# A change to a kernel

A Trainium2 kernel in raw Bass. Each change is traced through the code before it is run; then its result is given, and at the end why.

## The inputs

From the reference program:

~~~python
kernel_name = 'mk_macaron_d2_jaxref_r8_04b47e'
~~~

The reference program's inputs, by name, type and shape:

~~~text
L0_attn_x: float32 [8, 1024, 128]
L0_attn_W_in: float32 [128, 512]
L0_attn_conv_w: float32 [256, 1, 4]
L0_attn_W_x: float32 [256, 32]
L0_attn_W_dt: float32 [16, 256]
L0_attn_b_dt: float32 [256]
L0_attn_W_Bp: float32 [16, 256]
L0_attn_D_param: float32 [256]
L0_attn_W_out: float32 [256, 128]
L0_ffn_ln_w: float32 [128]
L0_ffn_Wg: float32 [128, 8]
L0_ffn_bg: float32 [8]
L0_ffn_W1a: float32 [8, 128, 512]
L0_ffn_b1a: float32 [8, 512]
L0_ffn_W1b: float32 [8, 128, 512]
L0_ffn_b1b: float32 [8, 512]
L0_ffn_W2: float32 [8, 512, 128]
L0_ffn_b2: float32 [8, 128]
L1_attn_in_proj_w: float32 [512, 128]
L1_attn_conv_w: float32 [256, 1, 4]
L1_attn_conv_b: float32 [256]
L1_attn_x_proj_w: float32 [192, 64]
L1_attn_dt_proj_w: float32 [256, 16]
L1_attn_dt_proj_b: float32 [256]
L1_attn_A_log: float32 [256, 16]
L1_attn_Dskip: float32 [256]
L1_attn_out_proj_w: float32 [128, 256]
L1_ffn_router_w: float32 [8, 128]
L1_ffn_w1: float32 [8, 128, 512]
L1_ffn_w2: float32 [8, 512, 128]
~~~

## The kernel

This version passes the check below. Parts that the changes do not touch are left out, as marked.

~~~python
import numpy as np
import concourse.bass as bass
from concourse import mybir
from contextlib import ExitStack, contextmanager
F32 = mybir.dt.float32
BF16 = mybir.dt.bfloat16
I32 = mybir.dt.int32
ALU = mybir.AluOpType
ACT = mybir.ActivationFunctionType
AX = mybir.AxisListType
P = 128
D = 128
SEQS = 8
SEQ = 1024
# ... lines 15 to 23 left out
LN_EPS = 1e-5
RMS_EPS = float(np.finfo(np.float32).eps)
GRP = 4
NG = NT // GRP
INNER = 256
HALVES = INNER // P
CONV = 4
def wait(eng, sem, value):
    if isinstance(value, int) and value <= 0:
        return
    eng.wait_ge(sem, value)
# ... lines 35 to 46 left out
def at(t, size=1):
    return slice(t * size, (t + 1) * size) if isinstance(t, int) else bass.ds(t * size, size)
# ... lines 49 to 59 left out
    before = nc.snapshot_sems()
# ... lines 61 to 108 left out
def row_statistics(nc, c, tag, mean, rstd, rms, loads):
    with ExitStack() as ctx:
        stats = ctx.enter_context(nc.sbuf_tensor(f"{tag}_stats", [P, NT, 6], F32))
        var = ctx.enter_context(nc.sbuf_tensor(f"{tag}_var", [P, NT], F32))
        dif = ctx.enter_context(nc.sbuf_tensor(f"{tag}_dif", [P, NT], F32))
# ... lines 114 to 143 left out
def moe(nc, c, tag, gated, w, gather):
# ... lines 145 to 148 left out
    with ExitStack() as ctx:
        def sb(name, shape, dt=F32):
            return ctx.enter_context(nc.sbuf_tensor(f"{tag}_{name}", shape, dt))
        def sem(name):
            return nc.alloc_semaphore(f"{tag}_{name}")
        packs = sb("packs", [P, E, PACK])
        gate_w = sb("gate_w", [D, E])
        rstd = sb("rstd", [P, NT])
        mean = sb("mean", [P, NT])
        weight, get_i = c.weight, c.get_i
# ... lines 159 to 179 left out
        with ExitStack() as rc:
            def rsb(name, shape, dt=F32):
                return rc.enter_context(nc.sbuf_tensor(f"{tag}_{name}", shape, dt))
# ... lines 183 to 203 left out
            keep = rsb("keep", [P, NT])
# ... lines 205 to 218 left out
            def rsem(name):
                return nc.alloc_semaphore(f"{tag}_{name}")
# ... lines 221 to 375 left out
                def turn(g, slot):
                    pe.wait_ge(xs_ready, g * GRP + GRP)
                    wait(pe, copied, g - 1)
                    for k in range(GRP):
                        ins = nc.tensor.transpose(tps[slot % 2][:, at(k, P)], xs[:, slot, k, :], c.ident[:, :])
                    ins.then_inc(transposed, 1)
# ... lines 382 to 475 left out
        with ExitStack() as rc:
            def rsb(name, shape, dt=F32):
                return rc.enter_context(nc.sbuf_tensor(f"{tag}_{name}", shape, dt))
            def bank(name):
                return rc.enter_context(nc.psum_tensor(f"{tag}_{name}", [P, 2, BLK], F32))
            def rsem(name):
                return nc.alloc_semaphore(f"{tag}_{name}")
            rows = rsb("rows", [P, 2, 2, D])
# ... lines 484 to 506 left out
            y_ready = rsem("y_ready")
# ... lines 508 to 527 left out
                def turn(b, slot):
                    pe.wait_ge(rows_loaded[slot], fills(b) * 32 + 32)
                    wait(pe, rowsT_ready, b)
                    for r in range(2):
                        ins = nc.tensor.transpose(T_ps[:, r, 0:P], rows[:, slot, r, :], c.ident[:, :])
                    ins.then_inc(rows_used, 1)
# ... lines 534 to 679 left out
        with ExitStack() as rc:
# ... lines 681 to 701 left out
            def _(dve):
                def fill(g, slot):
                    wait(dve, gathered[slot], (g // 2) * per)
                    for k in range(2):
                        nc.vector.tensor_copy(stage_i[:, slot, k, :], get_i[k][:, at(g, GRP)]).then_inc(index_staged, 1)
                def add(g, slot, last=False):
# ... lines 708 to 710 left out
                    for k in range(2):
# ... lines 712 to 716 left out
                        if k == 0:
                            dve.wait_ge(added, g * 2 * GRP + GRP)
# ... lines 719 to 726 left out
class Combined:
    TILES = SEQ // P
    LINKS = 7
    def __init__(self, nc, c, tag, sb, got):
        self.nc, self.c, self.got = nc, c, got
        self.mean = sb("mean", [P, NT])
        self.rstd = sb("rstd", [P, NT])
        self.index = sb("got_index", [P, 2, self.TILES], I32)
        self.stats = sb("stats", [P, self.TILES, 6])
# ... lines 736 to 738 left out
        def sem(name):
            return nc.alloc_semaphore(f"{tag}_{name}")
        self.index_staged, self.begun, self.gathered = sem("index_staged"), sem("get_begun"), sem("gathered")
        self.added, self.stat_step, self.link_step = sem("added"), sem("stat_step"), sem("stat_link")
        self.var_ready, self.root_ready, self.summed = sem("var_ready"), sem("root_ready"), sem("summed")
    def gather(self, pool, s):
        nc, n = self.nc, self.TILES
        wait(pool, self.added, s * 2 * n)
        for k in range(2):
            nc.gpsimd.tensor_copy(self.index[:, k, :], self.c.get_i[k][:, at(s, n)]).then_inc(self.index_staged, 1)
        pool.wait_ge(self.index_staged, s * 2 + 2)
        pool.sem_inc(self.begun, 1)
        for j in range(n):
            for k in range(2):
                pool.indirect_dma_start(self.got[:, k, j, :], None, self.c.rows_out,
                                        bass.IndirectOffsetOnAxis(self.index[:, k, j:j + 1], 0)
                                        ).then_inc(self.gathered, 16)
# ... lines 756 to 758 left out
    def add(self, dve, s):
        nc, c, n = self.nc, self.c, self.TILES
        dve.wait_ge(self.gathered, s * (2 * n * 16) + 2 * n * 16)
        for k in range(2):
            for j in range(n):
                t = s * n + j
                nc.vector.scalar_tensor_tensor(
                    out=c.x[:, at(t), :], in0=self.got[:, k, j, :].unsqueeze(1), scalar=c.weight[k][:, at(t)],
                    in1=c.x[:, at(t), :], op0=ALU.mult, op1=ALU.add).then_inc(self.added, 1)
            dve.wait_ge(self.added, s * 2 * n + (k + 1) * n)
        dve.sem_inc(self.summed, 1)
        for j in range(n):
            nc.vector.bn_stats(self.stats[:, j:j + 1, :], c.x[:, at(s * n + j), :]).then_inc(self.stat_step, 1)
        dve.wait_ge(self.stat_step, s * n + n)
        stats, dif, var, mean = self.stats, self.dif[:, :], self.var[:, :], self.mean[:, at(s, n)]
# ... lines 774 to 776 left out
        self.link(dve, s, 3, nc.vector.tensor_scalar(dif, dif, 0.25, LN_EPS, ALU.mult, ALU.add))
        nc.vector.scalar_tensor_tensor(out=var, in0=var, scalar=1.0 / D, in1=dif,
                                       op0=ALU.mult, op1=ALU.add).then_inc(self.var_ready, 1)
        self.link(dve, s, 4, nc.vector.tensor_tensor(mean, stats[:, :, 1], stats[:, :, 4], ALU.add))
        self.link(dve, s, 5, nc.vector.tensor_scalar(mean, mean, 0.5, None, ALU.mult))
    def take_root(self, act, s):
        act.wait_ge(self.var_ready, s + 1)
        self.nc.scalar.activation(self.root[:, :], self.var[:, :], ACT.Sqrt).then_inc(self.root_ready, 1)
    def invert(self, dve, s):
        dve.wait_ge(self.root_ready, s + 1)
        self.link(dve, s, 6, self.nc.vector.reciprocal(self.rstd[:, at(s, self.TILES)], self.root[:, :]))
# ... lines 788 to 812 stand in the diff
        z = [sb(f"z{i}", [P, HALVES, SEQ]) for i in range(2)]
        xp = sb("xp", [PAIR, SEQ])
# ... lines 815 to 924 stand in the diff
                    use = Use("out", s, g)
                    use.fill(pe)
                    for j in range(GRP):
                        for h in range(HALVES):
# ... lines 929 to 1055 stand in the diff
                    nc.vector.tensor_tensor_scan(y[:, h, :], keep[:, h, :], ub[:, h, :], 0.0,
# ... lines 1057 to 1090 stand in the diff
    TILES = SEQ // P
    ALLN = HALVES * NS
    PAIR = 2 * NS
    RING = 3
    STEPS = SEQS * ALLN
    with ExitStack() as ctx:
        def sb(name, shape, dt=F32):
            return ctx.enter_context(nc.sbuf_tensor(f"{tag}_{name}", shape, dt))
        def sem(name):
            return nc.alloc_semaphore(f"{tag}_{name}")
        def ps(name, width):
            return ctx.enter_context(nc.psum_tensor(f"{tag}_{name}", [P, width], F32))
        bc_rows = nc.dram_tensor(f"{tag}_bc_rows", [2, HALVES, 2, 2, NS, SEQ], F32, kind="Internal").ap()
        w_z = sb("w_z", [D, INNER])
        w_conv = sb("w_conv", [D, CONV, INNER])
        w_out = sb("w_out", [P, HALVES, D])
        w_xd = sb("w_xd", [P, HALVES, 3, 2, NS])
        w_dt = sb("w_dt", [PAIR, HALVES, P])
        d_skip = sb("d_skip", [P, HALVES])
        dt_b = sb("dt_b", [P, HALVES])
# ... lines 1111 to 1113 left out
        got = sb("got", [P, 2, TILES, D])
        index = sb("index", [P, 2, TILES], I32)
        stats = sb("stats", [P, TILES, 6])
        moments = sb("moments", [P, TILES, 2])
        rstd = sb("rstd", [P, TILES])
        spread = sb("spread", [P, TILES])
        minus_half = sb("minus_half", [P, TILES])
        shift = sb("shift", [P, TILES])
        xn = sb("xn", [P, TILES, D])
        xnT = sb("xnT", [D, CONV - 1 + SEQ])
# ... lines 1124 to 1131 left out
        taps = e[:, :, :].rearrange("p h t -> p (h t)")[:, 0:CONV * INNER].rearrange("p (k i) -> p k i", k=CONV)
# ... lines 1133 to 1139 left out
        banks = [ps(f"bank{i}", 512) for i in range(2)]
        loaded, cleared, conv_taps, decay_ready = sem("loaded"), sem("cleared"), sem("conv_taps"), sem("decay_ready")
        index_staged, gathered, added, stat_done = sem("index_staged"), sem("gathered"), sem("added"), sem("stat_done")
        moments_done, norm_step, xn_ready, abs_done = sem("moments_done"), sem("norm_step"), sem("xn_ready"), sem("abs_done")
        spread_ready, u_ready, z_ready = sem("spread_ready"), sem("u_ready"), sem("z_ready")
        bc_stored, soft_act, soft_pool = sem("bc_stored"), sem("soft_act"), sem("soft_pool")
        B_loaded = [sem(f"B_loaded{i}") for i in range(RING)]
        C_loaded = [sem(f"C_loaded{i}") for i in range(RING)]
        dA_ready, dBu_ready, scanned, prod_ready = sem("dA_ready"), sem("dBu_ready"), sem("scanned"), sem("prod_ready")
        prod_used, y_ready, y_gated = sem("prod_used"), sem("y_ready"), sem("y_gated")
        full = [sem(f"bank{i}_full") for i in range(2)]
        free = [sem(f"bank{i}_free") for i in range(2)]
        order = []
# ... lines 1153 to 1164 left out
        place = {key: i for i, key in enumerate(order)}
        class Use:
# ... lines 1167 to 1170 left out
            def fill(self, eng):
                wait(eng, self.free, self.before)
            def read(self, eng):
                eng.wait_ge(self.full, self.before + 1)
            def taken(self, eng):
                eng.wait_ge(self.free, self.before + 1)
        def windows(step, slot, step_last=False):
# ... lines 1178 to 1186 left out
        LOADS = 16 * (4 + 4 + 2 * 2 * HALVES)
        block = ctx.enter_context(nc.Block())
        @block.sync
        def _(sp):
            def load(dst, src, **kw):
                sp.dma_start(dst, src, **kw).then_inc(loaded, 16)
# ... lines 1193 to 1256 left out
            def gather(t, i):
                k, j = i // TILES, i % TILES
                if t > 0:
                    Use("sum", t - 1, 3).read(pool)
                pool.indirect_dma_start(got[:, k, j, :], None, c.rows_out,
                                        bass.IndirectOffsetOnAxis(index[:, k, j:j + 1], 0)).then_inc(gathered, 16)
            def take_root(t):
                pool.wait_ge(spread_ready, t * 2 + 2)
                nc.gpsimd.tensor_tensor(rstd[:, :], spread[:, :], minus_half[:, :], ALU.pow).then_inc(norm_step, 1)
                pool.wait_ge(norm_step, t * 2 + 1)
                nc.gpsimd.tensor_tensor(shift[:, :], shift[:, :], rstd[:, :], ALU.mult).then_inc(norm_step, 1)
# ... lines 1268 to 1284 left out
            def gate(s, h):
                pool.wait_ge(y_ready, s * HALVES + h + 1)
                pool.wait_ge(z_ready, s + 1)
                nc.gpsimd.tensor_tensor(y[:, h, :], y[:, h, :], z[:, h, :], ALU.mult).then_inc(y_gated, 1)
# ... lines 1289 to 1351 left out
            def turn_rows(t, g):
                use = Use("turned", t, g)
                pe.wait_ge(xn_ready, t * TILES + (g + 1) * GRP)
                use.fill(pe)
                for k in range(GRP):
                    ins = nc.tensor.transpose(use.ps[:, at(k, P)], xn[:, g * GRP + k, :], c.ident[:, :])
                ins.then_inc(use.full, 1)
# ... lines 1359 to 1426 left out
            def normalise(t):
                act.wait_ge(norm_step, t * 2 + 2)
                if t > 0:
                    Use("turned", t - 1, 1).read(act)
                for j in range(TILES):
                    nc.scalar.activation(xn[:, j:j + 1, :], c.x[:, at(t * TILES + j), :], ACT.Identity,
                                         scale=rstd[:, j:j + 1], bias=shift[:, j:j + 1]).then_inc(xn_ready, 1)
            def rows_turned(t, g):
                use = Use("turned", t, g)
                use.read(act)
                nc.scalar.copy(xnT[:, CONV - 1 + g * 512:CONV - 1 + (g + 1) * 512], use.ps[:, :]).then_inc(use.free, 1)
            def convolved(t, k):
                use = Use("conv", t, k)
                use.read(act)
                wait(act, y_ready, (t - 1) * HALVES)
                nc.scalar.activation(u[t % 2][:, k // HC, at(k % HC, 512)], use.ps[:, :], ACT.Identity,
                                     bias=conv_b[:, k // HC:k // HC + 1]).then_inc(use.free, 1)
# ... lines 1444 to 1528 left out
        def _(dve):
# ... lines 1530 to 1538 left out
            def statistics(t):
                dve.wait_ge(added, (t + 1) * 4)
                for j in range(TILES):
                    nc.vector.bn_stats(stats[:, j:j + 1, :], c.x[:, at(t * TILES + j), :]).then_inc(stat_done, 1)
# ... lines 1543 to 1550 left out
            def add_out(s, g):
                use = Use("out", s, g)
                use.read(dve)
                rows = at(s * 2 + g, GRP)
                nc.vector.tensor_tensor(c.x[:, rows, :], c.x[:, rows, :],
                                        use.ps[:, :].rearrange("p (j d) -> p j d", j=GRP), ALU.add).then_inc(use.free, 1)
# ... lines 1557 to 1563 left out
            def step(q):
# ... lines 1565 to 1567 left out
                nc.vector.tensor_tensor_scan(dA[q % 2][:, :], dA[q % 2][:, :], dBu[q % RING][:, :], 0.0,
                                             ALU.mult, ALU.add).then_inc(scanned, 1)
                if n == 0 and q > 0:
                    finish((q - 1) // ALLN, half_of(q - 1)[0])
                dve.wait_ge(scanned, q + 1)
# ... lines 1573 to 1588 left out
            dve.wait_ge(loaded, LOADS)
            for tap in range(CONV):
                nc.vector.tensor_tensor(w_conv[:, tap, :], w_u, taps[:, tap, :], ALU.mult).then_inc(conv_taps, 1)
            windows(step, slot)
def store_result(nc, c, out):
    with ExitStack() as ctx:
# ... lines 1595 to 1598 left out
        def _(sp):
            for q in range(4):
                sp.dma_start(o_v[:, at(q, NT // 4), :], c.x[:, at(q, NT // 4), :]).then_inc(stored, 16)
            sp.wait_ge(stored, 64)
def program(nc, a, out, stages=range(6)):
    with ExitStack() as ctx:
        def sb(name, shape, dt=F32):
            return ctx.enter_context(nc.sbuf_tensor(name, shape, dt))
        c = Core()
        c.x = sb("x_res", [P, NT, D])
        c.ident = sb("ident", [P, P])
        c.before = sb("before", [P, P], BF16)
        c.ones_bf = sb("ones_bf", [P, P], BF16)
        c.ones_f = sb("ones_f", [P, NT])
        c.weight = [sb(f"weight{k}", [P, NT]) for k in range(2)]
        c.get_i = [sb(f"get{k}", [P, NT], I32) for k in range(2)]
# ... lines 1615 to 1617 left out
        c.low = sb("low", [P, P])
# ... lines 1619 to 1621 left out
        c.rows_out = nc.dram_tensor("rows_out", [ROWS, D], F32, kind="Internal").ap()
        load_and_constants(nc, c, a["L0_attn_x"])
        def moe0(tag, gather):
# ... lines 1625 to 1628 left out
                 "b1a": a["L0_ffn_b1a"], "b1b": a["L0_ffn_b1b"], "b2": a["L0_ffn_b2"],
                 "n_loads": 2 + FC + 2 * FC + 1}
            moe(nc, c, tag, True, w, gather)
        def moe1(tag, gather):
            w = {"gate": a["L1_ffn_router_w"].rearrange("e d -> d e"),
                 "up": [(a["L1_ffn_w1"].rearrange("e d f -> d e f"), 0, F)],
                 "down": [a["L1_ffn_w2"][:, at(k, P), :].rearrange("e f d -> f e d") for k in range(FC)],
                 "n_loads": 1 + FC}
# ... lines 1637 to 1643 stand in the diff
            selective_scan(nc, c, tag, {
                "w_in": a["in_proj_T"], "w_out": a["out_proj_T"], "taps": a["conv_taps"],
                "conv_b": a["L1_attn_conv_b"], "d_skip": a["L1_attn_Dskip"], "dt_b": a["L1_attn_dt_proj_b"],
                "a_log": a["L1_attn_A_log"], "w_x": a["x_proj_T"], "w_dt": a["dt_proj_T"]})
        steps = [lambda: moe0("m0", False), lambda: scan0("s0"), lambda: moe0("m1", True),
                 lambda: moe1("m2", False), lambda: scan1("s1"), lambda: moe1("m3", True)]
        for s in stages:
            with layer_semaphores(nc):
                steps[s]()
        store_result(nc, c, out)
def laid_out(inputs):
    a = {k: np.ascontiguousarray(v) for k, v in inputs.items()}
    def by_turns(v):
        return np.ascontiguousarray(v.reshape(-1, HALVES, 2, P // 2, v.shape[-1]).transpose(0, 1, 3, 2, 4)).reshape(v.shape)
    a["in_proj_T"] = np.ascontiguousarray(by_turns(a["L1_attn_in_proj_w"]).T)
    a["out_proj_T"] = by_turns(np.ascontiguousarray(a["L1_attn_out_proj_w"].T))
    for name in ("L1_attn_conv_b", "L1_attn_Dskip", "L1_attn_dt_proj_b"):
# ... lines 1661 to 1670 stand in the diff
    import concourse.bacc as bacc
    from concourse.bass_utils import run_bass_kernel_spmd
    nc = bacc.Bacc("TRN2", target_bir_lowering=False, num_devices=1)
    arrays = laid_out(inputs)
    aps = {k: nc.dram_tensor(f"in_{k}", v.shape, mybir.dt.from_np(v.dtype), kind="ExternalInput").ap()
           for k, v in arrays.items()}
    out = nc.dram_tensor("out_x", (SEQS, SEQ, D), F32, kind="ExternalOutput").ap()
    program(nc, aps, out)
    r = run_bass_kernel_spmd(nc, [{f"in_{k}": v for k, v in arrays.items()}], core_ids=[0])
    return r.results[0]["out_x"]
~~~

## The check

Each version is built for the chip and then run in the instruction-level simulator with its race detector on. The run must end, and the outputs must be finite and agree with the reference within bounds. A version can fail by a data race, a semaphore race, a deadlock, NaN or inf, wrong values, a read of memory that it has not written, or a refusal by the build. The simulator fills memory that was never written with NaN and refuses most reads of bytes that still belong to an earlier tile. The race detector takes semaphore waits and drains, with what follows from them, as order. Queue order serves between TensorE's matmuls and transposes, except in the row-tile case below; on another engine it does not order a compute instruction's write after an earlier compute instruction's read, whatever the distance. It also counts as data races, when nothing orders them, two engines on one PSUM bank and 32-partition quadrant, reads included; two matmuls from different row tiles of one tiling mode into one bank and quadrant; and two Pool instructions in which different Q7 cores both read or both write the same 16 partitions, the cores being counted from each operand's start partition. A wait on an engine's compute instruction covers its earlier compute instructions. Most reads of SBUF or PSUM bytes last written under another tensor's name are refused, padding included.

## Change 1, to the kernel above

~~~diff
--- before.py
+++ after.py
@@ -788,25 +788,36 @@
 def gated_scan(nc, c, tag, w):
     NS = 16
     HC = SEQ // 512
+    TILES = SEQ // P
     PAIR = 2 * NS
+    BANKS = 8
+    ON_PE = (0,)
+    ON_DVE = tuple(m for m in range(HALVES) if m not in ON_PE)
     with ExitStack() as ctx:
         def sb(name, shape, dt=F32):
             return ctx.enter_context(nc.sbuf_tensor(f"{tag}_{name}", shape, dt))
         def sem(name):
             return nc.alloc_semaphore(f"{tag}_{name}")
-        got = sb("got", [P, 2, SEQ // P, D])
-        combined = Combined(nc, c, tag, sb, got)
-        mean, rstd = combined.mean, combined.rstd
         w_in = sb("w_in", [D, 2 * INNER])
+        w_conv = sb("w_conv", [D, CONV, INNER])
+        tap_rows = sb("tap_rows", [D, CONV, INNER])
+        taps = sb("taps", [P, HALVES, CONV])
         w_out = sb("w_out", [P, HALVES, D])
         w_x = sb("w_x", [P, HALVES, PAIR])
         w_dt = sb("w_dt", [PAIR, INNER])
         w_b = sb("w_b", [PAIR, INNER])
-        taps = sb("taps", [P, HALVES, CONV])
         d_skip = sb("d_skip", [P, HALVES])
         dt_b = sb("dt_b", [P, HALVES])
-        xn = sb("xn", [P, SEQ // P, D])
-        xnT = sb("xnT", [D, SEQ])
+        minus_half = sb("minus_half", [P, TILES])
+        got = sb("got", [P, 2, TILES, D])
+        index = sb("index", [P, 2, TILES], I32)
+        stats = sb("stats", [P, TILES, 6])
+        moments = sb("moments", [P, TILES, 2])
+        spread = sb("spread", [P, TILES])
+        rstd = sb("rstd", [P, TILES])
+        shift = sb("shift", [P, TILES])
+        xn = sb("xn", [P, TILES, D])
+        xnT = sb("xnT", [D, CONV - 1 + SEQ])
         xpad = sb("xpad", [P, HALVES, CONV - 1 + SEQ])
         conv = sb("conv", [P, HALVES, SEQ])
         u = [sb(f"u{i}", [P, HALVES, SEQ]) for i in range(2)]
@@ -815,110 +826,99 @@
         keep = sb("keep", [P, HALVES, SEQ])
         ub = sb("ub", [P, HALVES, SEQ])
         y = sb("y", [P, HALVES, SEQ])
-        loaded, cleared = sem("loaded"), sem("cleared")
-        xn_ready, xpad_ready, conv_step, conv_ready = sem("xn_ready"), sem("xpad_ready"), sem("conv_step"), sem("conv_ready")
-        u_ready, exp_ready, log_ready, soft_step = sem("u_ready"), sem("exp_ready"), sem("log_ready"), sem("soft_step")
-        scanned, y_ready, y_gated = sem("scanned"), sem("y_ready"), sem("y_gated")
-        ROLES = {"turned": (1, 2), "proj": (2, 4 * HC), "low": (1, HC), "wide": (2, 2 * HALVES * HC), "out": (2, 2)}
-        ps = {r: [ctx.enter_context(nc.psum_tensor(f"{tag}_{r}{i}", [P, 512], F32)) for i in range(n)]
-              for r, (n, _) in ROLES.items()}
-        full = {r: [sem(f"{r}{i}_full") for i in range(n)] for r, (n, _) in ROLES.items()}
-        free = {r: [sem(f"{r}{i}_free") for i in range(n)] for r, (n, _) in ROLES.items()}
+        banks = [ctx.enter_context(nc.psum_tensor(f"{tag}_bank{i}", [P, 512], F32)) for i in range(BANKS)]
+        full = [sem(f"bank{i}_full") for i in range(BANKS)]
+        free = [sem(f"bank{i}_free") for i in range(BANKS)]
+        loaded, cleared, conv_taps = sem("loaded"), sem("cleared"), sem("conv_taps")
+        index_staged, gathered, added, stat_done = sem("index_staged"), sem("gathered"), sem("added"), sem("stat_done")
+        moments_done, spread_ready, norm_step, xn_ready = (
+            sem("moments_done"), sem("spread_ready"), sem("norm_step"), sem("xn_ready"))
+        xpad_ready, conv_step, u_ready = sem("xpad_ready"), sem("conv_step"), sem("u_ready")
+        exp_ready, log_ready, clamped, scanned = sem("exp_ready"), sem("log_ready"), sem("clamped"), sem("scanned")
+        y_ready, y_gated = sem("y_ready"), sem("y_gated")
+        def has(s):
+            return 0 <= s < SEQS
+        order = []
+        for v in range(-3, SEQS + 1):
+            for s, uses in ((v - 1, (("out", 2),)), (v + 1, (("in", HALVES * HC), ("z", HALVES * HC))), (v + 2, (("turned", 2),)),
+                            (v + 3, (("sum", 4),)), (v + 1, (("low", HC), ("wide", 2 * HALVES * HC)))):
+                if has(s):
+                    order += [(role, s, k) for role, n in uses for k in range(n)]
+        place = {key: i for i, key in enumerate(order)}
         class Use:
             def __init__(self, role, s, k):
-                n, uses = ROLES[role]
-                self.before = s * (uses // n) + k // n
-                self.ps, self.full, self.free = ps[role][k % n], full[role][k % n], free[role][k % n]
-            def fill(self, pe):
-                wait(pe, self.free, self.before)
+                i = place[role, s, k]
+                self.before = i // BANKS
+                self.ps, self.full, self.free = banks[i % BANKS], full[i % BANKS], free[i % BANKS]
+            def fill(self, eng):
+                wait(eng, self.free, self.before)
             def read(self, eng):
                 eng.wait_ge(self.full, self.before + 1)
             def taken(self, eng):
                 eng.wait_ge(self.free, self.before + 1)
-        def turns(eng, turn):
-            turn(0, 0, True, False)
-            turn(1, 1, False, False)
-            with eng.Fori(1, (SEQS - 2) // 2) as i:
-                turn(i * 2, 0, False, False)
-                turn(i * 2 + 1, 1, False, False)
-            turn(SEQS - 2, 0, False, False)
-            turn(SEQS - 1, 1, False, True)
-        def has(s):
-            return not isinstance(s, int) or s < SEQS
+        in_order = [(m, cc) for m in ON_DVE + ON_PE for cc in range(HC)]
+        LOADS = 10 * 16
         block = ctx.enter_context(nc.Block())
-        LOADS = 8 * 16
         @block.sync
         def _(sp):
             def load(dst, src, **kw):
                 sp.dma_start(dst, src, **kw).then_inc(loaded, 16)
             load(w_in[:, :], w["w_in"])
+            load(tap_rows[:, :, :], w["taps"].rearrange("(a k) i -> a k i", a=1).to_broadcast([P, CONV, INNER]))
+            load(taps[:, :, :], w["taps"].rearrange("k (h p) -> p h k", p=P), allow_slow_non_contiguous=True)
             load(w_out[:, :, :], w["w_out"].rearrange("(h p) d -> p h d", p=P))
-            load(taps[:, :, :], w["conv_w"].rearrange("(h p) o k -> p h (o k)", p=P))
             load(d_skip[:, :], w["d_skip"].rearrange("(h p) -> p h", p=P), allow_slow_non_contiguous=True)
             load(dt_b[:, :], w["dt_b"].rearrange("(h p) -> p h", p=P), allow_slow_non_contiguous=True)
-            load(w_x[:, :, :], w["w_x"].rearrange("(h p) r -> p h r", p=P))
-            sp.wait_ge(cleared, 3)
+            load(w_x[:, 0, :], w["w_x"][0:P, :])
+            load(w_x[:, 1, :], w["w_x"][P:2 * P, :])
+            sp.wait_ge(cleared, 5)
             load(w_dt[0:NS, :], w["w_dt"])
             load(w_b[NS:PAIR, :], w["w_b"])
+            sp.wait_ge(loaded, LOADS)
         @block.gpsimd
         def _(pool):
             nc.gpsimd.memset(xpad[:, :, 0:CONV - 1], 0.0).then_inc(cleared, 1)
+            nc.gpsimd.memset(xnT[:, 0:CONV - 1], 0.0).then_inc(cleared, 1)
+            nc.gpsimd.memset(minus_half[:, :], -0.5).then_inc(cleared, 1)
             nc.gpsimd.memset(w_b[:, :], 0.0).then_inc(cleared, 1)
             nc.gpsimd.memset(w_dt[:, :], 0.0).then_inc(cleared, 1)
-            def gate(s, slot):
-                for h in range(HALVES):
-                    pool.wait_ge(y_ready, s * HALVES + h + 1)
-                    if h == 0:
-                        for k in range(2 * HC, 4 * HC):
-                            Use("proj", s, k).taken(pool)
-                    nc.gpsimd.tensor_tensor(y[:, h, :], y[:, h, :], z[slot][:, h, :], ALU.mult).then_inc(y_gated, 1)
-            def turn(s, slot, first, last):
-                if not first:
-                    gate(s - 1, 1 - slot)
-                if has(s + 2):
-                    combined.gather(pool, s + 2)
-            combined.gather(pool, 0)
-            combined.gather(pool, 1)
-            turns(pool, turn)
-            gate(SEQS - 1, 1)
+            def gather(t, part):
+                if part == 0:
+                    wait(pool, gathered, t * 2 * TILES * 16)
+                    for k in range(2):
+                        nc.gpsimd.tensor_copy(index[:, k, :], c.get_i[k][:, at(t, TILES)]).then_inc(index_staged, 1)
+                    pool.wait_ge(index_staged, t * 2 + 2)
+                    if t > 0:
+                        for k in range(4):
+                            Use("sum", t - 1, k).read(pool)
+                for j in range(2 * part, 2 * part + 2):
+                    for k in range(2):
+                        pool.indirect_dma_start(got[:, k, j, :], None, c.rows_out,
+                                                bass.IndirectOffsetOnAxis(index[:, k, j:j + 1], 0)).then_inc(gathered, 16)
+            def take_root(t):
+                pool.wait_ge(spread_ready, t * 2 + 2)
+                nc.gpsimd.tensor_tensor(rstd[:, :], spread[:, :], minus_half[:, :], ALU.pow).then_inc(norm_step, 1)
+                pool.wait_ge(norm_step, t * 2 + 1)
+                nc.gpsimd.tensor_tensor(shift[:, :], shift[:, :], rstd[:, :], ALU.mult).then_inc(norm_step, 1)
+            def gate(s, h):
+                pool.wait_ge(y_ready, s * HALVES + h + 1)
+                for k in range(HALVES * HC):
+                    Use("z", s, k).taken(pool)
+                nc.gpsimd.tensor_tensor(y[:, h, :], y[:, h, :], z[s % 2][:, h, :], ALU.mult).then_inc(y_gated, 1)
+            pool.wait_ge(cleared, 5)
+            for v in range(-3, SEQS + 1):
+                for part in range(4):
+                    if has(v + 3):
+                        gather(v + 3, part)
+                    if has(v + 2) and part == 0:
+                        take_root(v + 2)
+                    if has(v) and part >= 2:
+                        gate(v, part - 2)
         @block.tensor
         def _(pe):
             pe.wait_ge(loaded, LOADS)
-            def turn_rows(s):
-                for g in range(2):
-                    pe.wait_ge(xn_ready, s * 8 + (g + 1) * GRP)
-                    use = Use("turned", s, g)
-                    use.fill(pe)
-                    for k in range(GRP):
-                        ins = nc.tensor.transpose(use.ps[:, at(k, P)], xn[:, g * GRP + k, :], c.ident[:, :])
-                    ins.then_inc(use.full, 1)
-            def project_in(s):
-                Use("turned", s, 1).taken(pe)
-                for m in range(2 * HALVES):
-                    for cc in range(HC):
-                        use = Use("proj", s, m * HC + cc)
-                        use.fill(pe)
-                        nc.tensor.matmul(use.ps[:, :], w_in[:, at(m, P)], xnT[:, at(cc, 512)],
-                                         start=True, stop=True).then_inc(use.full, 1)
-            def middle(s, slot):
-                pe.wait_ge(u_ready, s * HALVES + HALVES)
-                for cc in range(HC):
-                    use = Use("low", s, cc)
-                    use.fill(pe)
-                    for h in range(HALVES):
-                        ins = nc.tensor.matmul(use.ps[0:PAIR, :], w_x[:, h, :], u[slot][:, h, at(cc, 512)],
-                                               start=(h == 0), stop=(h == HALVES - 1))
-                    ins.then_inc(use.full, 1)
-                Use("low", s, HC - 1).taken(pe)
-                k = 0
-                for wt in (w_dt, w_b):
-                    for h in range(HALVES):
-                        for cc in range(HC):
-                            use = Use("wide", s, k)
-                            k += 1
-                            use.fill(pe)
-                            nc.tensor.matmul(use.ps[:, :], wt[:, at(h, P)], xp[:, at(cc, 512)],
-                                             start=True, stop=True).then_inc(use.full, 1)
+            pe.wait_ge(cleared, 5)
+            pe.wait_ge(conv_taps, CONV)
             def project_out(s):
                 pe.wait_ge(y_gated, s * HALVES + HALVES)
                 for g in range(2):
@@ -929,127 +929,188 @@
                             ins = nc.tensor.matmul(use.ps[:, at(j, P)], y[:, h, at(g * GRP + j, P)], w_out[:, h, :],
                                                    start=(h == 0), stop=(h == HALVES - 1))
                     ins.then_inc(use.full, 1)
-            def turn(s, slot, first, last):
-                if not last:
-                    turn_rows(s + 1)
-                middle(s, slot)
-                if not last:
-                    project_in(s + 1)
-                if not first:
-                    project_out(s - 1)
-            turn_rows(0)
-            project_in(0)
-            turns(pe, turn)
-            project_out(SEQS - 1)
+            def project_in(t):
+                for g in range(2):
+                    Use("turned", t, g).taken(pe)
+                for k, (m, cc) in enumerate(in_order):
+                    use = Use("in", t, k)
+                    use.fill(pe)
+                    if m in ON_PE:
+                        for tap in range(CONV):
+                            ins = nc.tensor.matmul(use.ps[:, :], w_conv[:, tap, at(m, P)],
+                                                   xnT[:, cc * 512 + tap:cc * 512 + tap + 512],
+                                                   start=(tap == 0), stop=(tap == CONV - 1))
+                    else:
+                        ins = nc.tensor.matmul(use.ps[:, :], w_in[:, at(m, P)],
+                                               xnT[:, CONV - 1 + cc * 512:CONV - 1 + (cc + 1) * 512], start=True, stop=True)
+                    ins.then_inc(use.full, 1)
+                for k in range(HALVES * HC):
+                    use = Use("z", t, k)
+                    use.fill(pe)
+                    nc.tensor.matmul(use.ps[:, :], w_in[:, at(HALVES + k // HC, P)],
+                                     xnT[:, CONV - 1 + k % HC * 512:CONV - 1 + (k % HC + 1) * 512],
+                                     start=True, stop=True).then_inc(use.full, 1)
+            def turn_rows(t):
+                for g in range(2):
+                    use = Use("turned", t, g)
+                    pe.wait_ge(xn_ready, t * TILES + (g + 1) * GRP)
+                    use.fill(pe)
+                    for k in range(GRP):
+                        ins = nc.tensor.transpose(use.ps[:, at(k, P)], xn[:, g * GRP + k, :], c.ident[:, :])
+                    ins.then_inc(use.full, 1)
+            def project_low(t):
+                pe.wait_ge(u_ready, t * HALVES + HALVES)
+                for cc in range(HC):
+                    use = Use("low", t, cc)
+                    use.fill(pe)
+                    for h in range(HALVES):
+                        ins = nc.tensor.matmul(use.ps[0:PAIR, :], w_x[:, h, :], u[t % 2][:, h, at(cc, 512)],
+                                               start=(h == 0), stop=(h == HALVES - 1))
+                    ins.then_inc(use.full, 1)
+            def project_wide(t):
+                for cc in range(HC):
+                    Use("low", t, cc).taken(pe)
+                for k in range(2 * HALVES * HC):
+                    use = Use("wide", t, k)
+                    use.fill(pe)
+                    nc.tensor.matmul(use.ps[:, :], (w_dt, w_b)[k // (HALVES * HC)][:, at(k // HC % HALVES, P)],
+                                     xp[:, at(k % HC, 512)], start=True, stop=True).then_inc(use.full, 1)
+            for v in range(-3, SEQS + 1):
+                if has(v - 1):
+                    project_out(v - 1)
+                if has(v + 1):
+                    project_in(v + 1)
+                if has(v + 2):
+                    turn_rows(v + 2)
+                if has(v + 1):
+                    project_low(v + 1)
+                    project_wide(v + 1)
         @block.scalar
         def _(act):
             act.wait_ge(loaded, LOADS)
-            act.wait_ge(cleared, 1)
-            def rows_turned(s):
-                for g in range(2):
-                    use = Use("turned", s, g)
-                    use.read(act)
-                    if g == 0 and not (isinstance(s, int) and s == 0):
-                        Use("proj", s - 1, 4 * HC - 1).read(act)
-                        Use("proj", s - 1, 4 * HC - 2).read(act)
-                    nc.scalar.copy(xnT[:, at(g, 512)], use.ps[:, :]).then_inc(use.free, 1)
-            def projected(s, slot):
-                wait(act, conv_ready, s * HALVES)
-                wait(act, u_ready, s * HALVES)
-                for m in range(HALVES):
-                    for cc in range(HC):
-                        use = Use("proj", s, m * HC + cc)
-                        use.read(act)
-                        nc.scalar.copy(xpad[:, m, CONV - 1 + cc * 512:CONV - 1 + (cc + 1) * 512], use.ps[:, :]).then_inc(xpad_ready, 1)
-                        nc.scalar.activation(conv[:, m, at(cc, 512)], use.ps[:, :], ACT.Copy,
-                                             scale=taps[:, m, CONV - 1:CONV]).then_inc(use.free, 1)
-                wait(act, y_gated, (s - 1) * HALVES)
-                for m in range(HALVES):
-                    for cc in range(HC):
-                        use = Use("proj", s, (HALVES + m) * HC + cc)
-                        use.read(act)
-                        nc.scalar.activation(z[slot][:, m, at(cc, 512)], use.ps[:, :], ACT.Silu).then_inc(use.free, 1)
-                wait(act, y_ready, (s - 1) * HALVES)
-                for m in range(HALVES):
-                    act.wait_ge(conv_ready, s * HALVES + m + 1)
-                    nc.scalar.activation(u[slot][:, m, :], conv[:, m, :], ACT.Silu).then_inc(u_ready, 1)
-            def middle(s):
-                for cc in range(HC):
-                    use = Use("low", s, cc)
-                    use.read(act)
-                    if cc == 0 and not (isinstance(s, int) and s == 0):
-                        for k in (2 * HALVES * HC - 2, 2 * HALVES * HC - 1):
-                            Use("wide", s - 1, k).read(act)
-                    nc.scalar.copy(xp[:, at(cc, 512)], use.ps[0:PAIR, :]).then_inc(use.free, 1)
+            act.wait_ge(cleared, 5)
+            def keep_of(s):
                 for k in (HALVES * HC - 2, HALVES * HC - 1):
                     Use("wide", s, k).taken(act)
                 nc.scalar.activation(keep[:, :, :], keep[:, :, :], ACT.Exp).then_inc(exp_ready, 1)
                 act.wait_ge(exp_ready, s + 1)
                 nc.scalar.activation(keep[:, :, :], keep[:, :, :], ACT.Ln, bias=1.0).then_inc(log_ready, 1)
-            def turn(s, slot, first, last):
-                if not last:
-                    rows_turned(s + 1)
-                middle(s)
-                if not last:
-                    projected(s + 1, 1 - slot)
-                if has(s + 2):
-                    combined.take_root(act, s + 2)
-            combined.take_root(act, 0)
-            rows_turned(0)
-            combined.take_root(act, 1)
-            projected(0, 0)
-            turns(act, turn)
+            def normalise(t):
+                act.wait_ge(norm_step, t * 2 + 2)
+                if t > 0:
+                    Use("turned", t - 1, 1).read(act)
+                for j in range(TILES):
+                    nc.scalar.activation(xn[:, j:j + 1, :], c.x[:, at(t * TILES + j), :], ACT.Identity,
+                                         scale=rstd[:, j:j + 1], bias=shift[:, j:j + 1]).then_inc(xn_ready, 1)
+            def projected(t):
+                wait(act, y_ready, (t - 2) * HALVES + HALVES)
+                for k, (m, cc) in enumerate(in_order):
+                    use = Use("in", t, k)
+                    use.read(act)
+                    if m in ON_PE:
+                        nc.scalar.activation(u[t % 2][:, m, at(cc, 512)], use.ps[:, :], ACT.Silu).then_inc(use.free, 1)
+                    else:
+                        wait(act, conv_step, t * len(ON_DVE) * (CONV - 1))
+                        nc.scalar.copy(xpad[:, m, CONV - 1 + cc * 512:CONV - 1 + (cc + 1) * 512], use.ps[:, :]).then_inc(xpad_ready, 1)
+                        wait(act, u_ready, t * HALVES)
+                        nc.scalar.activation(conv[:, m, at(cc, 512)], use.ps[:, :], ACT.Copy,
+                                             scale=taps[:, m, CONV - 1:CONV]).then_inc(use.free, 1)
+                for k, (m, cc) in enumerate(in_order):
+                    if m in ON_PE:
+                        Use("in", t, k).taken(act)
+                act.sem_inc(u_ready, len(ON_PE))
+            def gates(t):
+                wait(act, y_gated, (t - 2) * HALVES + HALVES)
+                for k in range(HALVES * HC):
+                    use = Use("z", t, k)
+                    use.read(act)
+                    nc.scalar.activation(z[t % 2][:, k // HC, at(k % HC, 512)], use.ps[:, :], ACT.Silu).then_inc(use.free, 1)
+            def convolved(t):
+                for i, m in enumerate(ON_DVE):
+                    act.wait_ge(conv_step, (t * len(ON_DVE) + i + 1) * (CONV - 1))
+                    nc.scalar.activation(u[t % 2][:, m, :], conv[:, m, :], ACT.Silu).then_inc(u_ready, 1)
+            def rows_turned(t):
+                for g in range(2):
+                    use = Use("turned", t, g)
+                    use.read(act)
+                    nc.scalar.copy(xnT[:, CONV - 1 + g * 512:CONV - 1 + (g + 1) * 512], use.ps[:, :]).then_inc(use.free, 1)
+            def scaled_rows(t):
+                act.wait_ge(gathered, (t + 1) * 2 * TILES * 16)
+                for i in range(4):
+                    k, g = i % 2, i // 2
+                    use = Use("sum", t, i)
+                    use.fill(act)
+                    for j in range(GRP):
+                        row = t * TILES + g * GRP + j
+                        ins = nc.scalar.activation(use.ps[:, at(j, P)], got[:, k, g * GRP + j, :], ACT.Copy,
+                                                   scale=c.weight[k][:, at(row)])
+                    ins.then_inc(use.full, 1)
+            def low_copied(t):
+                if t > 0:
+                    for k in range(BANKS):
+                        Use("wide", t - 1, k).read(act)
+                for cc in range(HC):
+                    use = Use("low", t, cc)
+                    use.read(act)
+                    nc.scalar.copy(xp[:, at(cc, 512)], use.ps[0:PAIR, :]).then_inc(use.free, 1)
+            for v in range(-3, SEQS + 1):
+                if has(v):
+                    keep_of(v)
+                if has(v + 2):
+                    normalise(v + 2)
+                if has(v + 1):
+                    projected(v + 1)
+                    convolved(v + 1)
+                    gates(v + 1)
+                if has(v + 2):
+                    rows_turned(v + 2)
+                if has(v + 1):
+                    low_copied(v + 1)
+                if has(v + 3):
+                    scaled_rows(v + 3)
         @block.vector
         def _(dve):
             dve.wait_ge(loaded, LOADS)
-            def normalise(s):
-                combined.invert(dve, s)
-                if not (isinstance(s, int) and s == 0):
-                    Use("turned", s - 1, 1).read(dve)
-                for j in range(SEQ // P):
-                    t = s * (SEQ // P) + j
-                    nc.vector.tensor_scalar(xn[:, j:j + 1, :], c.x[:, at(t), :], mean[:, at(t)], rstd[:, at(t)],
-                                            ALU.subtract, ALU.mult).then_inc(xn_ready, 1)
-            def convolve(s):
-                for m in range(HALVES):
-                    for cc in range(HC):
-                        Use("proj", s, m * HC + cc).taken(dve)
-                    dve.wait_ge(xpad_ready, s * HALVES * HC + (m + 1) * HC)
-                    for k in range(CONV - 2, -1, -1):
-                        ins = nc.vector.scalar_tensor_tensor(out=conv[:, m, :], in0=xpad[:, m, k:k + SEQ],
-                                                             scalar=taps[:, m, k:k + 1], in1=conv[:, m, :],
-                                                             op0=ALU.mult, op1=ALU.add)
-                        if k > 0:
-                            ins.then_inc(conv_step, 1)
-                            dve.wait_ge(conv_step, s * 4 + m * 2 + (CONV - 1 - k))
-                    ins.then_inc(conv_ready, 1)
-            def middle(s, slot):
-                wait(dve, scanned, s * HALVES)
-                k = 0
-                for h in range(HALVES):
-                    for cc in range(HC):
-                        use = Use("wide", s, k)
-                        k += 1
-                        use.read(dve)
-                        nc.vector.tensor_scalar(keep[:, h, at(cc, 512)], use.ps[:, :], dt_b[:, h:h + 1], 20.0,
-                                                ALU.add, ALU.min).then_inc(use.free, 1)
-                for h in range(HALVES):
-                    for cc in range(HC):
-                        use = Use("wide", s, k)
-                        k += 1
-                        use.read(dve)
-                        nc.vector.tensor_tensor(ub[:, h, at(cc, 512)], use.ps[:, :], u[slot][:, h, at(cc, 512)],
-                                                ALU.mult).then_inc(use.free, 1)
-            def scan(s, slot):
-                for k in (2 * HALVES * HC - 2, 2 * HALVES * HC - 1):
-                    Use("wide", s, k).taken(dve)
+            for tap in range(CONV):
+                nc.vector.tensor_tensor(w_conv[:, tap, :], w_in[:, 0:INNER], tap_rows[:, tap, :], ALU.mult).then_inc(conv_taps, 1)
+            def add_out(s):
+                for g in range(2):
+                    use = Use("out", s, g)
+                    use.read(dve)
+                    rows = at(s * 2 + g, GRP)
+                    nc.vector.tensor_tensor(c.x[:, rows, :], c.x[:, rows, :],
+                                            use.ps[:, :].rearrange("p (j d) -> p j d", j=GRP), ALU.add).then_inc(use.free, 1)
+            def statistics(t):
+                dve.wait_ge(added, (t + 1) * 4)
+                for j in range(TILES):
+                    nc.vector.bn_stats(stats[:, j:j + 1, :], c.x[:, at(t * TILES + j), :]).then_inc(stat_done, 1)
+                dve.wait_ge(stat_done, (t + 1) * TILES)
+                for j in range(TILES):
+                    nc.vector.bn_aggr(moments[:, j, :], stats[:, j, :]).then_inc(moments_done, 1)
+                dve.wait_ge(moments_done, (t + 1) * TILES)
+                wait(dve, xn_ready, t * TILES)
+                nc.vector.tensor_scalar(spread[:, :], moments[:, :, 1], LN_EPS, None, ALU.add).then_inc(spread_ready, 1)
+                nc.vector.tensor_scalar(shift[:, :], moments[:, :, 0], -1.0, None, ALU.mult).then_inc(spread_ready, 1)
+            def convolve(t):
+                for i, m in enumerate(ON_DVE):
+                    for k, (half, cc) in enumerate(in_order):
+                        if half == m:
+                            Use("in", t, k).taken(dve)
+                    done = (t * len(ON_DVE) + i) * (CONV - 1)
+                    for step in range(CONV - 1):
+                        k = CONV - 2 - step
+                        wait(dve, conv_step, done + step)
+                        nc.vector.scalar_tensor_tensor(out=conv[:, m, :], in0=xpad[:, m, k:k + SEQ],
+                                                       scalar=taps[:, m, k:k + 1], in1=conv[:, m, :],
+                                                       op0=ALU.mult, op1=ALU.add).then_inc(conv_step, 1)
+            def scan(s):
                 dve.wait_ge(log_ready, s + 1)
-                nc.vector.tensor_scalar(keep[:, :, :], keep[:, :, :], -1.0, 1.0, ALU.mult, ALU.add).then_inc(soft_step, 1)
-                dve.wait_ge(soft_step, s * 2 + 1)
+                nc.vector.tensor_scalar(keep[:, :, :], keep[:, :, :], -1.0, 1.0, ALU.mult, ALU.add).then_inc(clamped, 1)
+                dve.wait_ge(clamped, s * 2 + 1)
                 nc.vector.tensor_scalar(keep[:, :, :], keep[:, :, :], 0.0, float(np.float32(1) - np.float32(1e-4)),
-                                        ALU.max, ALU.min).then_inc(soft_step, 1)
-                dve.wait_ge(soft_step, s * 2 + 2)
-                if not (isinstance(s, int) and s == 0):
+                                        ALU.max, ALU.min).then_inc(clamped, 1)
+                dve.wait_ge(clamped, s * 2 + 2)
+                if s > 0:
                     for g in range(2):
                         Use("out", s - 1, g).read(dve)
                 for h in range(HALVES):
@@ -1057,34 +1118,43 @@
                                                  ALU.mult, ALU.add).then_inc(scanned, 1)
                 for h in range(HALVES):
                     dve.wait_ge(scanned, s * HALVES + h + 1)
-                    nc.vector.scalar_tensor_tensor(out=y[:, h, :], in0=u[slot][:, h, :], scalar=d_skip[:, h:h + 1],
+                    nc.vector.scalar_tensor_tensor(out=y[:, h, :], in0=u[s % 2][:, h, :], scalar=d_skip[:, h:h + 1],
                                                    in1=y[:, h, :], op0=ALU.mult, op1=ALU.add).then_inc(y_ready, 1)
-            def add_out(s):
-                for g in range(2):
-                    use = Use("out", s, g)
+            def combine(t):
+                for k in range(4):
+                    use = Use("sum", t, k)
                     use.read(dve)
-                    t = s * 2 + g
-                    nc.vector.tensor_tensor(c.x[:, at(t, GRP), :], c.x[:, at(t, GRP), :],
-                                            use.ps[:, :].rearrange("p (j d) -> p j d", j=GRP), ALU.add).then_inc(use.free, 1)
-            def turn(s, slot, first, last):
-                if not last:
-                    normalise(s + 1)
-                if not first:
-                    scan(s - 1, 1 - slot)
-                middle(s, slot)
-                if not last:
-                    convolve(s + 1)
-                if not first:
-                    add_out(s - 1)
-                if has(s + 2):
-                    combined.add(dve, s + 2)
-            combined.add(dve, 0)
-            normalise(0)
-            combined.add(dve, 1)
-            convolve(0)
-            turns(dve, turn)
-            scan(SEQS - 1, 1)
-            add_out(SEQS - 1)
+                    wait(dve, added, t * 4 + k)
+                    rows = at(t * 2 + k // 2, GRP)
+                    nc.vector.tensor_tensor(c.x[:, rows, :], c.x[:, rows, :],
+                                            use.ps[:, :].rearrange("p (j d) -> p j d", j=GRP), ALU.add).then_inc(added, 1)
+                    dve.wait_ge(added, t * 4 + k + 1)
+                    dve.sem_inc(use.free, 1)
+            def widened(t):
+                wait(dve, scanned, t * HALVES)
+                for k in range(2 * HALVES * HC):
+                    h, cc = k // HC % HALVES, k % HC
+                    use = Use("wide", t, k)
+                    use.read(dve)
+                    if k < HALVES * HC:
+                        nc.vector.tensor_scalar(keep[:, h, at(cc, 512)], use.ps[:, :], dt_b[:, h:h + 1], 20.0,
+                                                ALU.add, ALU.min).then_inc(use.free, 1)
+                    else:
+                        nc.vector.tensor_tensor(ub[:, h, at(cc, 512)], use.ps[:, :], u[t % 2][:, h, at(cc, 512)],
+                                                ALU.mult).then_inc(use.free, 1)
+            for v in range(-3, SEQS + 1):
+                if has(v - 1):
+                    add_out(v - 1)
+                if has(v + 2):
+                    statistics(v + 2)
+                if has(v + 1):
+                    convolve(v + 1)
+                if has(v):
+                    scan(v)
+                if has(v + 1):
+                    widened(v + 1)
+                if has(v + 3):
+                    combine(v + 3)
 def selective_scan(nc, c, tag, w):
     NS = 16
     HC = SEQ // 512
@@ -1637,7 +1707,7 @@
             moe(nc, c, tag, False, w, gather)
         def scan0(tag):
             gated_scan(nc, c, tag, {
-                "w_in": a["L0_attn_W_in"], "w_out": a["L0_attn_W_out"], "conv_w": a["L0_attn_conv_w"],
+                "w_in": a["L0_attn_W_in"], "w_out": a["L0_attn_W_out"], "taps": a["conv_taps0"],
                 "d_skip": a["L0_attn_D_param"], "dt_b": a["L0_attn_b_dt"], "w_x": a["L0_attn_W_x"],
                 "w_dt": a["L0_attn_W_dt"], "w_b": a["L0_attn_W_Bp"]})
         def scan1(tag):
@@ -1661,10 +1731,11 @@
         a[name] = by_turns(a[name].reshape(INNER, 1)).reshape(INNER)
     a["L1_attn_A_log"] = by_turns(a["L1_attn_A_log"])
     a["conv_taps"] = np.ascontiguousarray(by_turns(a["L1_attn_conv_w"][:, 0, :]).T)
+    a["conv_taps0"] = np.ascontiguousarray(a["L0_attn_conv_w"][:, 0, :].T)
     a["x_proj_T"] = np.ascontiguousarray(a["L1_attn_x_proj_w"].reshape(4, 48, 64).transpose(2, 0, 1))
     a["dt_proj_T"] = np.ascontiguousarray(a["L1_attn_dt_proj_w"].reshape(4, 64, 16).transpose(2, 0, 1))
     for name in ("L1_attn_in_proj_w", "L1_attn_out_proj_w", "L1_attn_x_proj_w", "L1_attn_dt_proj_w",
-                 "L1_attn_conv_w"):
+                 "L1_attn_conv_w", "L0_attn_conv_w"):
         del a[name]
     return a
 def kernel(**inputs):
~~~

### Trace

1. Hunks in order.
- Buffers: `Combined` is dropped. New are `w_conv`, `tap_rows`, `minus_half`, `index`, `stats`, `moments`, `spread`, `rstd`, `shift` and a padded `xnT`.
- PSUM: five role pools give way to `banks`, eight [P, 512] tensors. They are handed out by the list `order`, with `full[i]`/`free[i]` per bank.
- Sync: ten loads, with w_dt and w_b after `cleared` 5.
- Pool: five memsets, `gather` in four parts, `take_root`, `gate`.
- PE: `project_out`, `project_in`, `turn_rows`, `project_low`, `project_wide`.
- ACT: `keep_of`, `normalise`, `projected`, `convolved`, `gates`, `rows_turned`, `low_copied`, `scaled_rows`.
- DVE: `w_conv` products, `add_out`, `statistics`, `convolve`, `scan`, `widened`, `combine`.
- Inputs: `conv_taps0` is added and the original convolution weight deleted.

2. Loads and clears. The loads are w_in, tap_rows, taps, w_out, d_skip, dt_b, two w_x halves, w_dt and w_b: ten, and `LOADS = 10 * 16`. The memsets are xpad, xnT, minus_half, w_b and w_dt: five, matching `sp.wait_ge(cleared, 5)`. The DMAs into w_dt and w_b follow that wait. `w_conv` is made on DVE after `loaded`, and PE waits `conv_taps` 4. All agree.

3. Space. Each bank is 512 fp32, 2 KiB; eight fill PSUM, as did the old 1+2+1+2+2. In SBUF the growth is about 8 KiB from `w_conv` and `tap_rows`, less the removed means. The visible buffers of this layer come to roughly 105 KiB beside 32 KiB of `x_res`. No total near 208 KiB appears.

4. Bank positions. For each v, `order` takes out(v-1) 2, in(v+1) 4, z(v+1) 4, turned(v+2) 2, sum(v+3) 4, low(v+1) 2, wide(v+1) 8, where the sequence exists.
- v=-3: sum(0) at 0-3.
- v=-2: turned(0) at 4-5, sum(1) at 6-9.
- v=-1: in(0) 10-13, z(0) 14-17, turned(1) 18-19, sum(2) 20-23, low(0) 24-25, wide(0) 26-33.
Bank is i % 8, and a fill waits `free >= i // 8`.

5. v=-3. Pool gathers 0. ACT `scaled_rows(0)` fills 0-3 with `before` 0. DVE `combine(0)` reads each, adds, waits on `added`, then `dve.sem_inc(use.free, 1)`; banks 0-3 have one free each. The explicit wait before the sequencer-side increment puts the add's completion ahead of the release.

6. v=-2. DVE `statistics(0)` needs `added` 4, which holds. Pool's `take_root(0)` makes rstd and shift, and ACT `normalise(0)` needs `norm_step` 2. PE transposes into uses 4 and 5, both first uses; ACT copies them and frees banks 4, 5. Sum(1) at 6, 7 is fresh; 8, 9 are banks 0, 1 with one free. DVE `combine(1)` follows `statistics(0)` and releases 6-9. Nothing sticks.

7. v=-1, first half. PE `project_in(0)`: uses 10-13 are banks 2, 3, 4, 5, each with one free required and present. ACT `projected(0)` drains them in `in_order` (1,0), (1,1), (0,0), (0,1). The `conv_step` and `u_ready` thresholds are 0 at t=0. `convolve(0)` waits for uses 10 and 11 to be taken, does three taps, and `convolved(0)` waits `conv_step` 3: it agrees. z at 14-17 needs banks 6, 7 freed once and 0, 1 twice: sum(0) and sum(1) supply those. `gates(0)` drains them. Turned(1) at 18-19 needs banks 2, 3 twice: sum(0) k=2,3 and in(0) k=0,1. It closes, and `rows_turned(1)` frees them.

8. Is xnT overwritten by `rows_turned(1)` while project_in(0) still reads? The transposes follow those matmuls on PE, and ACT reads after `full` of turned(1); a wait on an engine's compute instruction covers its earlier compute instructions. Ordered.

9. v=-1, low. Uses 24, 25 are banks 0, 1 with three frees needed: sum(0), sum(1), z(0) k=2,3. Present after `gates(0)`. `low_copied(0)` writes xp and frees them. `u_ready` reaches 2 by `act.sem_inc(u_ready, len(ON_PE))` plus `convolved`. PE enters `project_wide(0)`.

10. v=-1, wide. Use 26 is bank 2, needing three frees: sum(0), in(0), turned(1): present. Use 27 on bank 3 likewise. Use 28 is wide(0, k=2), bank 4, `before` = 28 // 8 = 3. The bank's earlier uses are 4 (turned(0,0)), 12 (in(0,2)) and 20 (sum(2,0)). So PE cannot pass `use.fill(pe)` until sum(2,0) has been freed.

11. Who frees sum(2,0)? Only `combine(2)`, by `dve.sem_inc(use.free, 1)`. DVE's loop at v=-1 runs `statistics(1)`, `convolve(0)`, `widened(v + 1)` = `widened(0)`, and then `combine(v + 3)` = `combine(2)`. `widened(0)` goes through k = 0..7 with `use.read(dve)` for each. At k=2 it waits for `full[4] >= 4`, which is the matmul of use 28.

12. Could something else fill or free bank 4 meanwhile? The full increments of bank 4 up to there are uses 4, 12 and 20, giving at most 3. The free increments are uses 4 and 12, giving 2. ACT does reach `scaled_rows(2)` and fills use 20 with `before` 2, since its `low_copied(0)` needs nothing from wide. That raises full to 3 and leaves free at 2. So PE waits for free 3, DVE waits for full 4, and the instruction that would give free 3 stands behind DVE's wait in the same in-order stream. The Trainium skill's PSUM and TensorE pages describe VectorE's queue as strict FIFO, so `combine(2)` cannot overtake. This is a cycle: PE use 28, then DVE `combine(2)`, then DVE `widened(0)` k=2, then PE use 28.

13. Does Pool or ACT have a way out? ACT at v=0 starts `keep_of(0)` and waits for wide k=2 and k=3 taken, so it stops as well. Pool goes no further than `take_root(2)` and waits for `spread_ready`, which DVE has not issued. All stop.

14. Other places, briefly. `gather(t)` rewrites `index` after all earlier `gathered`, and rewrites `got` after all four sum(t-1) fulls. `statistics` rewrites `moments` behind a wait on a later DVE instruction, and `shift`/`spread` behind `xn_ready`. PSUM writes by ACT are fp32. `minus_half` is written before the pow. No earlier fault is seen in the first trips.

15. Weighing. The sum uses stand ahead of wide in `order`, yet DVE releases them after consuming wide. The cycle at v=-1 depends on no timing, so it comes on every schedule. No race or refusal was found ahead of it. The forecast is a deadlock, with PE, DVE, ACT and Pool stopped in the first sequence of the gated scan.

Verdict before the run: it deadlocks (chance of passing: 3 in 100).

### Result

The version was refused by the build.

~~~text
ValueError: Unable to balance aps with more than 3 dims for APs s0_taps and in_conv_taps0 with shapes [128, 8, 1, 1] and [128, 2, 4, 1]; aps [[8, 128], [1, 8], [1, 1], [1, 1]] and [[1, 128], [128, 2], [256, 4], [1, 1]]
  line 1709, in scan0: gated_scan(nc, c, tag, {
  line 862, in gated_scan: @block.sync
  line 868, in _: load(taps[:, :, :], w["taps"].rearrange("k (h p) -> p h k", p=P), allow_slow_non_contiguous=True)
  line 865, in load: sp.dma_start(dst, src, **kw).then_inc(loaded, 16)
~~~

## Trying a fix

The message pairs `s0_taps`, [[8, 128], [1, 8], [1, 1], [1, 1]], with `in_conv_taps0`, [[1, 128], [128, 2], [256, 4], [1, 1]]. Destination h and k merge into one run of 8. In the source, steps 128 and 256 keep p, h, k and the unit element apart: four dims, over the limit of 3. The change's `load(taps[:, :, :], ...)` set this off. One load per half leaves p, k and the unit element, so the count becomes eleven. The other printed loads need at most three. Steps 10 to 12 also hold: use 28 needs `combine(2)`, which DVE runs after `widened(0)`. Curing only the load would leave that cycle. Moving `combine(v + 3)` ahead of `widened(v + 1)` matches `order`, where sum precedes wide, and ACT's `scaled_rows` waits for nothing from that widening.

~~~diff
--- before.py
+++ after.py
@@ -858,5 +858,5 @@
                 eng.wait_ge(self.free, self.before + 1)
         in_order = [(m, cc) for m in ON_DVE + ON_PE for cc in range(HC)]
-        LOADS = 10 * 16
+        LOADS = 11 * 16
         block = ctx.enter_context(nc.Block())
         @block.sync
@@ -866,5 +866,6 @@
             load(w_in[:, :], w["w_in"])
             load(tap_rows[:, :, :], w["taps"].rearrange("(a k) i -> a k i", a=1).to_broadcast([P, CONV, INNER]))
-            load(taps[:, :, :], w["taps"].rearrange("k (h p) -> p h k", p=P), allow_slow_non_contiguous=True)
+            for h in range(HALVES):
+                load(taps[:, h, :], w["taps"][:, at(h, P)].rearrange("k p -> p k"), allow_slow_non_contiguous=True)
             load(w_out[:, :, :], w["w_out"].rearrange("(h p) d -> p h d", p=P))
             load(d_skip[:, :], w["d_skip"].rearrange("(h p) -> p h", p=P), allow_slow_non_contiguous=True)
@@ -1152,8 +1153,8 @@
                 if has(v):
                     scan(v)
+                if has(v + 3):
+                    combine(v + 3)
                 if has(v + 1):
                     widened(v + 1)
-                if has(v + 3):
-                    combine(v + 3)
 def selective_scan(nc, c, tag, w):
     NS = 16
~~~

Each half now has three source dims, and `LOADS` counts eleven transfers. `combine(2)` can free banks 4 to 7 before `widened(0)` asks for them; from v=0 on, its gathers need only `gate(v, 0)`, which follows `scan(v)` and not the widening. The last turns, where uses drop out of `order`, show no cycle either. The remaining risk is an ordering fault or space shortage that the early refusal hid. A pass is more likely than not. Chance of passing: 77 in 100.

The patched version passed the check.

The run confirms that both fixes together pass; neither was tested alone, and the patched version was not run on a chip. The patch cures both faults and keeps the change. It costs one more DMA, and `widened(v + 1)` now waits behind the gathers of `combine(v + 3)`. By the same reading, moving `("sum", 4)` after wide in `order` would also break the cycle. The forecast's "need only `gate(v, 0)`" is false: `take_root(v + 2)` and `Use("sum", t - 1, k).read(pool)` also stand ahead.

## Why change 1 failed

The deciding rule comes from the message: both sides of a DMA have to balance within three dims. Before the change the convolution weights were loaded by `w["conv_w"].rearrange("(h p) o k -> p h (o k)", p=P)`, whose taps lie next to each other, so the last step was 1 and no unit dim was added.

The second fault follows a rule of in-order streams over shared banks: an engine that both reads one use and frees an earlier one on the same bank has to free the earlier one first. Before the change, `ROLES` gave wide two banks of its own, and the gathered rows were added from SBUF without PSUM, so no wide fill waited for a sum.

On a chip. The build refuses this version, so no program exists and nothing reaches a chip.

The trace in hindsight. Step 2 fell short, though its counts hold. It counted the ten loads against `LOADS = 10 * 16` and closed with "All agree", without writing out any load's access pattern. The changed source of the taps load was printed beside the removed `w["conv_w"]` form, and its tap step of `INNER` elements was a sign to question; `allow_slow_non_contiguous=True` says nothing of the number of dims.

Steps 10 to 12 trace a real cycle from printed lines, but the build refused first, so no run showed it. The patched version has not got it, since DVE runs `combine(v + 3)` before `widened(v + 1)`. Step 15's forecast of a deadlock as the result was false: it found no refusal, and one came first.

To carry over. When a change gives a DMA a new source layout, write out step and count for every dim on both sides after merging, adding one for a last step that is not 1, and question any that needs a fourth before tracing semaphores.
